# A change to a kernel

A Trainium2 kernel in raw Bass for eight cores. Each change is traced through the code before it is run; then its result is given, and at the end why.

## The inputs

The reference program's inputs, by name, type and shape, before any split over the cores:

~~~text
L0_attn_hidden_states: float32 [8, 2048, 1024]
L0_attn_Wq: float32 [256, 1024]
L0_attn_Wk: float32 [256, 1024]
L0_attn_Wv: float32 [1024, 1024]
L0_attn_Wo: float32 [1024, 1024]
L0_attn_g_weight: float32 [64]
L0_ffn_W1: float32 [4096, 1024]
L0_ffn_b1: float32 [4096]
L0_ffn_W2: float32 [1024, 4096]
L0_ffn_b2: float32 [1024]
~~~

## The kernel

This version passes the check below. Parts that the changes do not touch are left out, as marked.

~~~python
import contextlib
import math
import numpy as np
import concourse.bass as bass
import concourse.mybir as mybir
from concourse.bass_utils import run_bass_kernel_spmd
F32 = mybir.dt.float32
BF16 = mybir.dt.bfloat16
AF = mybir.ActivationFunctionType
ALU = mybir.AluOpType
AX = mybir.AxisListType.X
T = 2048
D = 1024
E = 64
FF = 4096
NT = 16
KD = 8
NI = 32
NJ = 32
# ... lines 20 to 22 left out
SBUF_BASE = 16512
EMPTIED_BY = {"q": "D", "k": "D", "qk": "D", "qg": "A", "qv": "AD", "s": "A",
# ... lines 25 to 31 stand in the diff
def turned_first(i):
    t = ln_tile(i - 1) if i else None
# ... lines 34 to 36 left out
def own_unit(n):
    if 16 <= n < 28:
        return ("kx", n)
    return ("v", n) if n % 16 == 15 else ("vk", n)
# ... lines 41 to 62 left out
    order = [("q", 0), ("k", 0), ("qg", 0)]
# ... lines 64 to 80 left out
UNITS = unit_table()
UID = {u: n for n, u in enumerate(UNITS)}
A_DONE = []
D_DONE = []
for _kind, _n in UNITS:
    A_DONE.append((A_DONE[-1] if A_DONE else 0) + ("A" in EMPTIED_BY[_kind]))
    D_DONE.append((D_DONE[-1] if D_DONE else 0) + ("D" in EMPTIED_BY[_kind]))
# ... lines 88 to 104 stand in the diff
for _n in range(2, 16):
    GP_LOADS[9 + _n] = GP_LOADS.get(9 + _n, []) + [_n]
# ... lines 107 to 109 left out
A1_SLOT = list(range(10, 26))
A1_DVE = list(range(6)) + list(range(6, 16, 2))
# ... lines 112 to 121 stand in the diff
    wqk_d = nc.dram_tensor("wqk", [2, 128, KD, 256], F32, kind="ExternalInput").ap()
    wv_d = nc.dram_tensor("wv", [2, KD, 128, 512], F32, kind="ExternalInput").ap()
    wo_d = nc.dram_tensor("wo", [KD, 2, 128, 512], F32, kind="ExternalInput").ap()
    g_d = nc.dram_tensor("g128", [128, 1], F32, kind="ExternalInput").ap()
    w1_d = nc.dram_tensor("w1r", [16, 4, 128, 512], F32, kind="ExternalInput").ap()
    b1_d = nc.dram_tensor("b1r", [128, 32], F32, kind="ExternalInput").ap()
    w2_d = nc.dram_tensor("w2r", [16, 4, 128, 512], F32, kind="ExternalInput").ap()
# ... lines 129 to 134 stand in the diff
    xnT = at("xnT", [128, NT, KD, 128], BF16, 0)
# ... lines 136 to 154 stand in the diff
    xr = at("xr", [128, 4, D], F32, 60)
    xn_tm = at("xn_tm", [128, 2, D], BF16, 200)
# ... lines 157 to 160 left out
    wo = at("wo_sb", [128, KD, D], BF16, 100)
# ... lines 162 to 185 left out
    C_G, C_EPS, C_BI, C_Z, C_O, C_J = 0, 1, 2, 3, 4, 12
    C_S1, C_S2, C_TH, C_T1, C_T1N, C_T2, C_T2N = 5, 6, 7, 8, 9, 10, 11
    C_A1, C_A2 = 16, 32
    C_B1 = 48
# ... lines 190 to 196 left out
    C_ONES = 256
    def cc(col, n=1):
        return consts[:, col:col + n]
    nc.const_aps.register(F32, 0.0, cc(C_Z))
    nc.const_aps.register(F32, 1.0, cc(C_O))
    pSS = nc.alloc_psum_tensor("pSS", [128, 1024], F32)
# ... lines 203 to 212 stand in the diff
    def banks(key):
        return (pSS, pW, pY)[PAIR_NO[UID[key]]][:]
    ctx = contextlib.ExitStack()
    def S(name):
        return ctx.enter_context(nc.semaphore(name))
    class Ring:
        def __init__(self, name, k):
            self.s = [S(f"{name}{n}") for n in range(k)]
        def inc(self, dma, i):
            dma.then_inc(self.s[i % len(self.s)], 16)
        def wait_done(self, e, i):
            e.wait_ge(self.s[i % len(self.s)], 16 * (i // len(self.s) + 1))
    dC = S("dC"); dB2 = S("dB2"); dX = Ring("dX", 4); dA2 = Ring("dA2", 2)
    dQK = [S("dQK0"), S("dQK1")]; dV0 = [S("dV0a"), S("dV0b")]; dV1 = [S("dV1a"), S("dV1b")]; dWO = S("dWO")
    dQS = S("dQS"); dQP = S("dQP"); dQR = S("dQR"); dYT = Ring("dYT", 2); dXS = Ring("dXS", 2)
    dRS = Ring("dRS", 3); dRL = Ring("dRL", 2); dO = Ring("dO", 2)
# ... lines 229 to 242 stand in the diff
    def unit_filled(e, key):
        e.wait_ge(pWU, UID[key] + 1)
    def unit_emptied(e, key):
        if "A" in EMPTIED_BY[key[0]]:
            e.wait_ge(aW, A_DONE[UID[key]])
        if "D" in EMPTIED_BY[key[0]]:
            e.wait_ge(dW, D_DONE[UID[key]])
# ... lines 250 to 253 left out
    def q_ready(e, B):
        unit_emptied(e, ("qk" if B else "q", B))
# ... lines 256 to 261 stand in the diff
        else:
            unit_emptied(e, ("t", t))
# ... lines 264 to 271 left out
    def sync_stream(e):
# ... lines 273 to 300 left out
        def res_out(c):
            unit_emptied(e, ("wo", 16 + c))
            dRS.inc(e.dma_start(out=res_scr[c * 128:(c + 1) * 128, :],
                                in_=rst[:, c % 3, :]), c)
# ... lines 305 to 310 left out
        for i in range(NI):
# ... lines 312 to 318 left out
                q_block(e, i // 4 + 1, range(8 - Q_SHARE), dQS)
                q_raw(i // 4 + 1)
# ... lines 321 to 337 stand in the diff
                                in_=res_scr[t * 128:(t + 1) * 128,
                                            dh * 512:(dh + 1) * 512]), n)
            if n >= 2:
                e.wait_ge(dRX, n - 1)
            dXS.inc(e.dma_start(out=xs[:, n % 2, :],
# ... lines 343 to 360 stand in the diff
        for n in (30, 31):
            dO.wait_done(e, n)
    def gp_stream(e):
# ... lines 364 to 392 left out
        def load(n):
            kind, u = LOADS[n]
            before = [m for m in range(n) if STG[m] == STG[n]]
            if before:
                was, wu = LOADS[before[-1]]
                if was == "a1" and wu in A1_DVE:
                    e.wait_ge(sA1D, A1_DVE.index(wu) + 1)
                elif was == "a1":
                    e.wait_ge(sA1, A1_ACT.index(wu) + 1)
                else:
                    e.wait_ge({"t1": sT1, "t2": sT2}[was], wu + 1)
# ... lines 404 to 409 stand in the diff
            e.affine_select(am, am, [[0, 8], [1, 128]], ALU.is_ge, 0.0, base=0,
# ... lines 411 to 421 left out
            if i == 10:
# ... lines 423 to 428 stand in the diff
        su = [0]
        def pub(ins):
            su[0] += 1
            ins.then_inc(sSU, 1)
        def fence():
            e.wait_ge(sSU, su[0])
        def ln_a(t):
            dX.wait_done(e, t)
            s6 = C_ST + 12 * (t % 2)
            e.bn_stats(cc(s6, 6), xr[:, t % 4, 0:512]).then_inc(sLB, 1)
            e.bn_stats(cc(s6 + 6, 6), xr[:, t % 4, 512:1024]).then_inc(sLB, 1)
            e.wait_ge(sLB, 2 * t + 2)
            e.bn_aggr(cc(C_MV + 2 * (t % 2), 2), cc(s6, 12)).then_inc(sLA, 1)
        def ln_b(t):
            e.wait_ge(sLS, t + 1)
            e.reciprocal(cc(C_RC + t % 2), cc(C_SD + t % 2)).then_inc(sLR, 1)
            if t >= T_PE + 2:
                unit_filled(e, ("t", t - 2))
            elif t >= 2:
                e.wait_ge(pT, t - 1)
            e.wait_ge(sLR, t + 1)
            e.tensor_scalar(xn_tm[:, t % 2, :], xr[:, t % 4, :],
                            cc(C_MV + 2 * (t % 2)), cc(C_RC + t % 2),
                            ALU.subtract, ALU.mult).then_inc(sXN, 1)
# ... lines 453 to 458 left out
        t2 = tio[:].rearrange("p a b -> p (a b)")
# ... lines 460 to 571 left out
        def square_sums(i):
            b = i % 2
            e.wait_ge(aYS, i + 1)
            e.tensor_reduce(cc(C_SS + 8 * b, 8),
                            ysq[:].rearrange("p (h f) -> p h f", h=8, f=E),
                            AX, ALU.add).then_inc(dRD, 1)
        def empty_wo(i):
            c = i - 16
            unit_filled(e, ("wo", i))
            if c >= 3:
                dRS.wait_done(e, c - 3)
            e.tensor_copy(rst[:, c % 3, :], banks(("wo", i))).then_inc(dW, 1)
        def abs_sum(key, col):
            load_done(e, key)
            e.tensor_reduce(cc(col), stg[:, STG[LID[key]], :], AX, ALU.add,
                            apply_absolute_value=True).then_inc(sA1D, 1)
        def sum_part(i):
            if i in A1_SLOT and A1_SLOT.index(i) in A1_DVE:
                n = A1_SLOT.index(i)
                abs_sum(("a1", n), C_A1 + n)
# ... lines 592 to 598 stand in the diff
            e.wait_ge(sTH, n + 1)
            e.tensor_scalar(cc(col), cc(C_TH), 0.5, None, ALU.mult).then_inc(sTC, 1)
            e.tensor_scalar(cc(col + 1), cc(C_TH), -0.5, None,
                            ALU.mult).then_inc(sTC, 1)
            e.wait_ge(sTC, 2 * n + 2)
        tern = [0]
        def ternary(dst, key, col, done, part=slice(0, 2048)):
            load_done(e, key)
            src = stg[:, STG[LID[key]], part]
            dst = dst[:, part]
            e.tensor_single_scalar(dst, src, cc(col + 1), ALU.is_lt).then_inc(sTA, 1)
            tern[0] += 1
            e.wait_ge(sTA, tern[0])
            last = e.scalar_tensor_tensor(dst, src, cc(col), dst, ALU.is_gt,
                                          ALU.subtract)
# ... lines 614 to 633 stand in the diff
            e.tensor_scalar(qblk[:, 0, h, :], qkT[:, 0, 0, :], hmask[:, h:h + 1], None,
# ... lines 635 to 638 left out
        for i in range(NI):
# ... lines 640 to 652 left out
            if i % 16 < 15:
                e.wait_ge(pU, updates(i))
# ... lines 655 to 685 left out
            if i == TH_SLOT - 1:
                e.wait_ge(sA1, len(A1_ACT))
                e.wait_ge(sA1D, len(A1_DVE))
                e.tensor_reduce(cc(C_S1), cc(C_A1, 16), AX, ALU.add).then_inc(sTR, 1)
            if i == TH_SLOT:
                unit_filled(e, ("th", 0))
                e.tensor_copy(cc(C_S1), bank(("th", 0))[:, 0:1]).then_inc(dW, 1)
                unit_emptied(e, ("th", 0))
# ... lines 694 to 729 stand in the diff
            dXS.wait_done(e, n)
# ... lines 731 to 742 stand in the diff
        def ln_sqrt(t):
            e.wait_ge(sLA, t + 1)
            e.activation(cc(C_SD + t % 2), cc(C_MV + 2 * (t % 2) + 1), AF.Sqrt,
                         bias=cc(C_EPS)).then_inc(sLS, 1)
        def empty_own(n):
            key = own_unit(n)
            unit_filled(e, key)
            if key[0] in ("vk", "v"):
                ins = e.copy(vk[:, n % 2, 0:512], bank(key))
            else:
                ins = e.copy(vk[:, n % 2, 512:1024], bank(key))
            ins.then_inc(aW, 1)
# ... lines 755 to 798 left out
        for i in range(NI):
# ... lines 800 to 816 left out
            if i % 16 < 15:
                e.wait_ge(pU, updates(i))
                e.mul(st0[:], pST[:, 0:512], 1.0 / 32).then_inc(aS0, 1)
# ... lines 820 to 827 left out
            e.wait_ge(pYD, i + 1)
# ... lines 829 to 832 left out
            if side_unit(i) is not None and side_unit(i)[0] != "qk":
# ... lines 834 to 845 stand in the diff
            for kd in range(KD):
                mm = e.matmul(dst, wqk[:, hf, kd, o:o + 128],
# ... lines 848 to 850 left out
        def proj_v(dst, n):
# ... lines 852 to 855 left out
            for kd in range(KD):
                mm = e.matmul(dst, xnT[:, c, kd, :], wv[:, hf, kd, :],
# ... lines 858 to 965 left out
        def y_within(i):
# ... lines 967 to 973 left out
            mm.then_inc(pYD, 1)
        def update(i):
            b = i % 2
            first = i % 16 == 0
# ... lines 978 to 983 left out
            for g in range(2):
                mm = e.matmul(pST[:, 512 + 256 * g:768 + 256 * g], kf1[:, b, g, :],
                              values(i)[:, 256 * g:256 * g + 256],
                              start=(first and g == 0), stop=True,
                              skip_group_check=True)
            mm.then_inc(pU, 1)
        def proj_out(i):
# ... lines 991 to 998 stand in the diff
            dYT.wait_done(e, i)
            e.wait_ge(sWOG, KD)
            for dh in range(2):
                for k in range(KD):
                    mm = e.matmul(bank(key, dh), yT[:, c, k, :],
                                  wo[:, k, 512 * dh:512 * dh + 512],
                                  start=(k == 0), stop=(k == KD - 1))
            mm.then_inc(pWU, 1)
        e.wait_ge(sSU, N_FIRST)
        for t in range(T_PE):
            turn(TURN[t][:], t).then_inc(pT, 1)
# ... lines 1010 to 1012 left out
        for i in range(NI):
# ... lines 1014 to 1044 left out
            if i == TH_SLOT:
                bank_free(e, ("th", 0))
# ... lines 1047 to 1111 stand in the diff
            block.tensor(ten_stream)
# ... lines 1113 to 1116 left out
def kernel(L0_attn_hidden_states, L0_attn_Wq, L0_attn_Wk, L0_attn_Wv,
           L0_attn_Wo, L0_attn_g_weight, L0_ffn_W1, L0_ffn_b1, L0_ffn_W2,
           L0_ffn_b2):
    def f32(a):
        return np.asarray(a, dtype=np.float32)
    def packed(a):
        return np.ascontiguousarray(a)
# ... lines 1124 to 1128 left out
    wo = packed(f32(L0_attn_Wo).T.reshape(KD, 128, 2, 512).transpose(0, 2, 1, 3))
    g128 = packed(np.tile(f32(L0_attn_g_weight), 2).reshape(128, 1))
    w1r = packed(f32(L0_ffn_W1).T.reshape(KD, 128, 16, 2, 128)
# ... lines 1132 to 1140 stand in the diff
              "b1r": b1r, "w2r": w2r, "b2r": b2r}
    in_maps = [dict(shared, x=packed(x[c])) for c in range(8)]
    res = run_bass_kernel_spmd(nc, in_maps, core_ids=list(range(8)))
# ... lines 1144 to 1146 left out
~~~

## The check

Each version is built for the chip and then run in the instruction-level simulator with its race detector on. The run must end, and the outputs must be finite and agree with the reference within bounds. A version can fail by a data race, a semaphore race, a deadlock, NaN or inf, wrong values, a read of memory that it has not written, or a refusal by the build. The simulator fills memory that was never written with NaN and refuses most reads of bytes that still belong to an earlier tile.

## Change 1, to the kernel above

~~~diff
--- before.py
+++ after.py
@@ -25,7 +25,6 @@
               "vk": "AD", "v": "A", "kx": "A", "q2": "A", "vv": "A", "v1": "A", "t": "A",
               "wo": "D", "th": "D"}
 TH_SLOT = 26
-TH2_J = 20
 def ln_tile(i):
     return {0: 5, 1: 6, 2: 8, 3: 9}.get(i, i + 7 if i <= 8 else None)
 LN_LATE = {0: 4, 2: 7, 4: 10}
@@ -88,17 +87,20 @@
 PAIR_NO = [(n - UID[("s", 31)]) % 2 for n in range(len(UNITS))]
 assert PAIR_NO[UID[("wo", 28)]] == 1
 PAIR_NO[UID[("wo", 29)]] = 1
-PAIR_NO[UID[("wo", 30)]] = 0
-PAIR_NO[UID[("wo", 31)]] = 2
+PAIR_NO[UID[("wo", 30)]] = 2
+PAIR_NO[UID[("wo", 31)]] = 1
 LAST_ON_PAIR = [max([m for m in range(n) if PAIR_NO[m] == PAIR_NO[n]], default=None)
                 for n in range(len(UNITS))]
-LOADS = [("a1", n) for n in range(16)] + [("t1", n) for n in range(13)]
-LOADS += [("t2", 0), ("t1", 13), ("t2", 1), ("t1", 14), ("t2", 2), ("t1", 15)]
+LOADS = [("a1", n) for n in range(16)] + [("t1", n) for n in range(11)]
+LOADS += [("t2", 0), ("t1", 11), ("t1", 12), ("t2", 1), ("t1", 13), ("t1", 14),
+          ("t2", 2), ("t1", 15)]
 LOADS += [("t2", n) for n in range(3, 16)]
 LID = {x: n for n, x in enumerate(LOADS)}
 STG = [n % 2 for n in range(len(LOADS))]
-STG[LID[("t2", 14)]] = 1
-STG[LID[("t2", 15)]] = 1
+for _n in range(11, 16):
+    STG[LID[("t1", _n)]] = 0
+for _n in range(16):
+    STG[LID[("t2", _n)]] = 1 if _n < 3 else (_n + 1) % 2
 ORD = [STG[:n + 1].count(STG[n]) for n in range(len(LOADS))]
 GP_Q = {3: 1, 6: 2, 10: 3, 14: 4, 18: 5, 22: 6, 26: 7}
 GP_LOADS = {8: [0, 1], 25: [16], 26: [17], 30: [18]}
@@ -112,10 +114,54 @@
 A1_ACT = list(range(7, 16, 2))
 def updates(i):
     return i + 1 if i < 15 else i
-def pair_of(g):
-    if g < 4:
-        return ("SS", "ST", "ST", "W")[g]
-    return ("SS", "ST", "W", "Y")[g % 4]
+NU = 16
+NG = 2 * NU
+PRODUCTS = ("P1", "P5", "P4", "P6", "P2", "P3", "P7")
+def up_order():
+    order = []
+    for g in range(NG):
+        for name in PRODUCTS:
+            if name != "P4":
+                order.append((g, name))
+            elif g >= 2:
+                order.append((g - 1, "P4"))
+        if g == 0:
+            order.append((0, "P4"))
+    return order + [(NG - 1, "P4")]
+UP_NO = {x: n + 1 for n, x in enumerate(up_order())}
+DOWN_NO = {}
+for _q in (0, 1):
+    for _b in ("C11", "C12", "C21", "C22"):
+        DOWN_NO[(_q, _b)] = len(DOWN_NO) + 1
+for _q in range(2, 8):
+    for _b in ("P1", "P5", "P6", "P2", "P7", "P3", "P4"):
+        DOWN_NO[(_q, _b)] = len(DOWN_NO) + 1
+OUT = []
+for _q in range(8):
+    _a, _b = 8 * (_q // 4) + _q % 4, 8 * (_q // 4) + 4 + _q % 4
+    if _q < 2:
+        OUT += [("C11", _a, 0), ("C12", _a, 1), ("C21", _b, 0), ("C22", _b, 1)]
+    else:
+        OUT += [("C11", _a, 0), ("C22", _b, 1), ("C12", _a, 1), ("C21", _b, 0)]
+def out_no(q, name):
+    return 4 * q + [x[0] for x in OUT[4 * q:4 * q + 4]].index(name)
+LAST_OF = {"C11": "P2", "C22": "P7", "C12": "P3", "C21": "P4"}
+ROW_SUMS = {}
+for _k in range(4):
+    ROW_SUMS[10 + _k] = [("T1", 0, _k)]
+    ROW_SUMS[14 + _k] = [("T2", 0, _k), ("T1", 1, _k)]
+    ROW_SUMS[18 + _k] = [("T4", 0, _k), ("T2", 1, _k)]
+    ROW_SUMS[22 + _k] = [("T4", 1, _k), ("T3", 0, _k)]
+ROW_SUMS[14] = [("T2", 0, 0)]
+ROW_SUMS[31] = [("T3", 1, _k) for _k in range(4)]
+ROW_SUMS[26] = [("T1", 1, 0), ("T2", 1, 0), ("T4", 1, 0)]
+ROW_SUMS[18] = [("T4", 0, 0)]
+ROW_SUMS[22] = [("T3", 0, 0)]
+ROW_NO = {}
+for _i in sorted(ROW_SUMS):
+    for _x in ROW_SUMS[_i]:
+        ROW_NO[_x] = len(ROW_NO) + 1
+assert len(ROW_NO) == 32
 def build_program():
     nc = bass.Bass("TRN2", target_bir_lowering=False)
     x_d = nc.dram_tensor("x", [T, D], F32, kind="ExternalInput").ap()
@@ -129,6 +175,7 @@
     b2_d = nc.dram_tensor("b2r", [1, D], F32, kind="ExternalInput").ap()
     out_d = nc.dram_tensor("out", [T, D], F32, kind="ExternalOutput").ap()
     res_scr = nc.dram_tensor("res_scr", [T, D], F32, kind="Internal").ap()
+    h_scr = nc.dram_tensor("h_scr", [NJ, 128, 4, 256], BF16, kind="Internal").ap()
     def at(name, shape, dt, off_kb):
         return nc.alloc_sbuf_tensor_at(name, shape, dt,
                                        offset=SBUF_BASE + int(off_kb * KB))
@@ -136,19 +183,32 @@
     stg = at("stg", [128, 2, 2048], F32, 32)
     consts = at("consts", [128, 384], F32, 204)
     b2bc = at("b2bc", [128, D], BF16, 205.5)
-    w1t = at("w1t", [128, 6, KD, 128], BF16, 48)
-    hT = at("hT", [128, NJ, T], BF16, 76)
-    w2t = ([at(f"w2t{u}", [128, 4, 512], BF16, 60 + 4 * u) for u in range(4)]
-           + [at("w2t4", [128, 4, 512], BF16, 52),
-              at("w2t5", [128, 4, 512], BF16, 56),
-              at("w2t6", [128, 4, 512], BF16, 48)]
-           + [at(f"w2t{7 + u}", [128, 4, 512], BF16, 4 * u) for u in range(7)]
-           + [at("w2t14", [128, 4, 512], BF16, 64)]
-           + [at("w2t15", [128, 4, 512], BF16, 60)])
-    stg2 = at("stg2", [128, 2, 2048], F32, 188)
-    xs = at("xs", [128, 2, 512], F32, 28)
-    res = at("res", [128, 2, 512], F32, 32)
-    osb = at("osb", [128, 2, 512], F32, 36)
+    w1c = [at(f"w1c{n}", [128, 7, 512], BF16, kb) for n, kb in enumerate((52, 92, 64))]
+    tx = {("T1", 0): at("tx10", [128, 4, 4, 128], BF16, 60),
+          ("T2", 0): at("tx20", [128, 4, 4, 128], BF16, 76),
+          ("T4", 0): at("tx40", [128, 4, 4, 128], BF16, 200),
+          ("T1", 1): at("tx11", [128, 4, 4, 128], BF16, 84),
+          ("T2", 1): at("tx21", [128, 4, 4, 128], BF16, 88),
+          ("T4", 1): at("tx41", [128, 4, 4, 128], BF16, 48)}
+    hP = [at("hP0", [128, 4, 16, 2, 128], BF16, 148),
+          at("hP1", [128, 4, 16, 2, 128], BF16, 116)]
+    hst = at("hst", [128, 2, 1024], BF16, 80)
+    s5 = at("s5", [128, 2, 512], F32, 180)
+    u2 = at("u2", [128, 2, 512], F32, 184)
+    stg2 = at("stg2", [128, 2, 2048], F32, 100)
+    w2r_at = (188, 192, 196, 72, 100, 104, 108, 112, 76, 84, 88, 92, 96, 64, 68, 80)
+    wr = [at(f"wr{u}", [128, 4, 512], BF16, kb) for u, kb in enumerate(w2r_at)]
+    tw = {"T1": at("tw1", [128, 16, 512], BF16, 0),
+          "T2": at("tw2", [128, 16, 512], BF16, 16),
+          "T4": at("tw4", [128, 16, 512], BF16, 48)}
+    hS = {"S1": at("hS1", [128, 16, 128], BF16, 200),
+          "S2": at("hS2", [128, 16, 128], BF16, 184),
+          "S4": at("hS4", [128, 16, 128], BF16, 32)}
+    ds5 = at("ds5", [128, 512], F32, 180)
+    du2 = at("du2", [128, 512], F32, 182)
+    xs = at("xs", [128, 2, 512], F32, 36)
+    res = at("res", [128, 2, 512], F32, 40)
+    osb = at("osb", [128, 2, 512], F32, 44)
     rst = at("rst", [128, 3, D], F32, 64)
     wqk = at("wqk_sb", [128, 2, KD, 256], BF16, 76)
     wv = at("wv_sb", [128, 2, KD, 512], BF16, 84)
@@ -203,10 +263,22 @@
     pST = nc.alloc_psum_tensor("pST", [128, 1024], F32)
     pY = nc.alloc_psum_tensor("pY", [128, 1024], F32)
     pW = nc.alloc_psum_tensor("pW", [128, 1024], F32)
-    PAIR = {"SS": pSS, "ST": pST, "Y": pY, "W": pW}
-    def out_bank(n):
-        t = (pSS, pSS, pST, pST, pW, pW, pY, pY)[n % 8]
-        return t[:, 512 * (n % 2):512 * (n % 2) + 512]
+    def set_of(g):
+        return (pSS, pST) if g == 0 or g % 2 else (pW, pY)
+    def set_before(g):
+        return {0: None, 1: 0, 2: None}.get(g, g - 2)
+    def up_bank(g, name):
+        v, w = set_of(g)
+        return {"C11": v[:, 0:512], "C12": v[:, 512:1024],
+                "C21": w[:, 0:512], "C22": w[:, 512:1024]}[name]
+    def down_bank(q, name):
+        v, w = (pSS, pST) if q % 2 else (pW, pY)
+        return {"C11": v[:, 0:512], "C12": v[:, 512:1024],
+                "C21": w[:, 0:512], "C22": w[:, 512:1024]}[name]
+    def h_part(q, u, par, half):
+        return hP[u // 8][:, q % 4, 2 * (u % 8) + par, half, :]
+    def h_parts(q, jh, par, half):
+        return hP[jh][:, q % 4, par:16:2, half, :]
     def bank(key, half=0):
         t = (pSS, pW, pY)[PAIR_NO[UID[key]]]
         return t[:, 512 * half:512 * half + 512]
@@ -229,14 +301,20 @@
     dL = [S("dL0"), S("dL1")]
     sIO = S("sIO"); gMK = S("gMK"); sMS = S("sMS"); sSU = S("sSU")
     sLB = S("sLB"); sLA = S("sLA"); sLS = S("sLS"); sLR = S("sLR"); sXN = S("sXN")
-    pWU = S("pWU"); pYD = S("pYD"); pU = S("pU"); pH = S("pH")
-    pTH = S("pTH"); pO = S("pO"); pT = S("pT")
+    pWU = S("pWU"); pYD = S("pYD"); pU = S("pU")
+    pTH = S("pTH"); pT = S("pT"); pP = S("pP"); pD = S("pD")
     aT = S("aT"); aW = S("aW"); aYS = S("aYS"); aRS = S("aRS"); aS0 = S("aS0")
-    sA1 = S("sA1"); sA1D = S("sA1D"); sA2 = S("sA2"); aG = S("aG")
+    sA1 = S("sA1"); sA1D = S("sA1D"); sA2 = [S("sA2a"), S("sA2d")]; aG = S("aG")
+    aSD = S("aSD"); aS5 = S("aS5"); aU2 = S("aU2")
+    aDS = S("aDS"); aD5 = S("aD5"); aDU = S("aDU")
     dQM = S("dQM"); dW = S("dW"); dKF = S("dKF"); dRD = S("dRD"); dRC = S("dRC")
     dNM = S("dNM"); dS1 = S("dS1"); sTR = S("sTR"); sTH = S("sTH"); sTC = S("sTC")
     sWOG = S("sWOG"); sT1 = S("sT1"); sT2 = S("sT2"); sTA = S("sTA")
-    dRB = S("dRB"); dRX = S("dRX"); dOE = S("dOE")
+    dRB = S("dRB"); dRX = S("dRX"); dOE = S("dOE"); dRU = S("dRU")
+    dC12 = S("dC12"); dC22 = S("dC22"); gX = S("gX")
+    sWA = S("sWA"); sWS = S("sWS"); sTW = S("sTW"); sTWA = S("sTWA"); sHA = S("sHA")
+    sH = {"S1": S("sH1"), "S2": S("sH2"), "S3": S("sH3"), "S4": S("sH4")}
+    dHS = [S("dHS0"), S("dHS1")]; dHL = Ring("dHL", 2)
     def load_done(e, key):
         n = LID[key]
         e.wait_ge(dL[STG[n]], 16 * ORD[n])
@@ -256,6 +334,12 @@
     def k_ready(e, B):
         unit_emptied(e, ("qk" if B else "k", B))
     TURN = (pW, pSS, pST, pY)
+    def product(e, g, name):
+        e.wait_ge(pP, UP_NO[(g, name)])
+    def down_product(e, q, name):
+        e.wait_ge(pD, DOWN_NO[(q, name)])
+    def evicted(e, q, name):
+        e.wait_ge(dOE, out_no(q, name) + 1)
     def turned(e, t):
         if t < T_PE:
             e.wait_ge(aT, t + 1)
@@ -321,17 +405,30 @@
             if i >= 19:
                 res_out(i - 19)
         y_out(31)
-        dYT.wait_done(e, 31)
-        for n in range(16):
-            if n < 3:
-                res_out(13 + n)
+        for c in (13, 14, 15):
+            res_out(c)
+        def a2_in(n):
             if n >= 2:
-                e.wait_ge(sA2, n - 1)
+                e.wait_ge(sA2[n % 2], n // 2)
+            else:
+                unit_filled(e, ("wo", 31))
             dA2.inc(e.dma_start(
                 out=stg2[:, n % 2, :].rearrange("p (m f) -> p m f", m=4, f=512),
                 in_=w2_d[n].rearrange("m p f -> p m f")), n)
+        def spill(u):
+            for par in range(2):
+                e.wait_ge(aG, 2 * (2 * u + 1) + 1 + par)
+                e.dma_start(out=h_scr[2 * u + par].rearrange("p k x -> p (k x)"),
+                            in_=hst[:, par, :]).then_inc(dHS[par], 16)
+        a2_in(0)
+        a2_in(1)
+        for u in range(NU):
+            spill(u)
+            for n in (2 * u + 2, 2 * u + 3):
+                if n < 16:
+                    a2_in(n)
         def res_in(n):
-            t, dh = (n % 16), n // 16
+            name, t, dh = OUT[n]
             if n >= 2:
                 e.wait_ge(dOE, n - 1)
             dRL.inc(e.dma_start(out=res[:, n % 2, :],
@@ -343,18 +440,29 @@
                                 in_=x_d[t * 128:(t + 1) * 128,
                                         dh * 512:(dh + 1) * 512]), n)
         def final_out(n):
-            t, dh = (n % 16), n // 16
+            name, t, dh = OUT[n]
             e.wait_ge(dOE, n + 1)
             dO.inc(e.dma_start(out=out_d[t * 128:(t + 1) * 128,
                                          dh * 512:(dh + 1) * 512],
                                in_=osb[:, n % 2, :]), n)
-        e.wait_ge(sT2, 14)
+        def h_in(q):
+            for jh in range(2):
+                dHL.inc(e.dma_start(
+                    out=hP[jh][:, q % 4, :, :, :].rearrange("p j h t -> p j (h t)"),
+                    in_=h_scr[16 * jh:16 * jh + 16, :, q % 4, :].rearrange(
+                        "j p x -> p j x")), 2 * (q - 4) + jh)
+        e.wait_ge(sT2, 16)
         for c in (13, 14, 15):
             dRS.wait_done(e, c)
-        e.wait_ge(pH, 2 * NJ)
+        for par in range(2):
+            e.wait_ge(dHS[par], 16 * NU)
         res_in(0)
         res_in(1)
         for n in range(32):
+            if n in (0, 4, 12, 16):
+                q = {0: 0, 4: 1, 12: 2, 16: 3}[n]
+                down_product(e, q, "C22" if q < 2 else "P4")
+                h_in(q + 4)
             final_out(n)
             if n + 2 < 32:
                 res_in(n + 2)
@@ -404,6 +512,36 @@
             src = w1_d[u] if kind in ("a1", "t1") else w2_d[u]
             e.dma_start(out=stg[:, STG[n], :].rearrange("p (m f) -> p m f", m=4, f=512),
                         in_=src.rearrange("m p f -> p m f")).then_inc(dL[STG[n]], 16)
+        def row_sum(name, p, k):
+            a, b = 8 * p + k, 8 * p + 4 + k
+            if name == "T1":
+                if k == 0:
+                    for t in range(8 * p, 8 * p + 8):
+                        turned(e, t)
+                    unit_filled(e, ("qk", 3) if p == 0 else own_unit(15))
+                ins = e.tensor_tensor(tx[("T1", p)][:, k, :, :], xnT[:, b, 0:4, :],
+                                      xnT[:, a, 0:4, :], ALU.subtract)
+            elif name == "T2":
+                e.wait_ge(gX, ROW_NO[("T1", p, k)])
+                ins = e.tensor_tensor(tx[("T2", p)][:, k, :, :], xnT[:, b, 4:8, :],
+                                      tx[("T1", p)][:, k, :, :], ALU.subtract)
+            elif name == "T4":
+                e.wait_ge(gX, ROW_NO[("T2", p, k)])
+                if p == 0:
+                    unit_filled(e, ("t", 15))
+                else:
+                    e.wait_ge(pYD, 20)
+                ins = e.tensor_tensor(tx[("T4", p)][:, k, :, :], xnT[:, a, 4:8, :],
+                                      tx[("T2", p)][:, k, :, :], ALU.subtract)
+            else:
+                e.wait_ge(gX, ROW_NO[("T1", p, k)])
+                if p == 0:
+                    unit_filled(e, ("qk", 5))
+                else:
+                    unit_filled(e, own_unit(31))
+                ins = e.tensor_tensor(xnT[:, b, 0:4, :], xnT[:, b, 4:8, :],
+                                      xnT[:, b, 0:4, :], ALU.subtract)
+            ins.then_inc(gX, 1)
         for i in range(NI):
             am = Am[:, i % 2, :, :]
             unit_emptied(e, ("s", i))
@@ -423,6 +561,8 @@
                 e.dma_start(out=b2bc[:], in_=b2_d.broadcast_to([128, D])).then_inc(dB2, 16)
             for n in GP_LOADS.get(i, []):
                 load(n)
+            for name, p, k in ROW_SUMS.get(i, []):
+                row_sum(name, p, k)
         for n in range(19, len(LOADS)):
             load(n)
     def vec_stream(e):
@@ -592,7 +732,7 @@
         def abs_sum2(n):
             dA2.wait_done(e, n)
             e.tensor_reduce(cc(C_A2 + n), stg2[:, n % 2, :], AX, ALU.add,
-                            apply_absolute_value=True).then_inc(sA2, 1)
+                            apply_absolute_value=True).then_inc(sA2[1], 1)
         def threshold(src, n, col):
             e.tensor_scalar(cc(C_TH), src, 1.0 / (FF * D), 1e-8, ALU.mult,
                             ALU.max).then_inc(sTH, 1)
@@ -614,20 +754,51 @@
             if part.stop == 2048:
                 last.then_inc(done, 1)
         def ternary1(u, part=slice(0, 2048)):
-            if u >= 3:
-                e.wait_ge(pH, 4 * (u - 2))
-            s = (2 * u) % 6
-            ternary(w1t[:, s:s + 2, :, :].rearrange("p s k f -> p (s k f)"),
-                    ("t1", u), C_T1, sT1, part)
-        def ternary2(u):
-            if u == 0:
+            if u == 1:
+                unit_filled(e, own_unit(31))
+            if u == 2:
                 for c in (13, 14, 15):
                     dRS.wait_done(e, c)
-            if u >= 4:
-                e.wait_ge(pH, {4: 56, 5: 60}.get(u, 64))
-            if u >= 14:
-                e.wait_ge(pO, 16)
-            ternary(w2t[u][:].rearrange("p j f -> p (j f)"), ("t2", u), C_T2, sT2)
+            if u >= 3:
+                product(e, 2 * (u - 3) + 1, "P4")
+            ternary(w1c[u % 3][:, 0:4, :].rearrange("p m f -> p (m f)"),
+                    ("t1", u), C_T1, sT1, part)
+        def sums1(u):
+            w = w1c[u % 3]
+            e.wait_ge(sT1, u + 1)
+            e.tensor_tensor(w[:, 4, :], w[:, 2, :], w[:, 3, :], ALU.add).then_inc(sWA, 1)
+            e.wait_ge(sWA, 2 * u + 1)
+            e.tensor_tensor(w[:, 5, :], w[:, 4, :], w[:, 0, :],
+                            ALU.subtract).then_inc(sWA, 1)
+            e.tensor_tensor(w[:, 2, :], w[:, 0, :], w[:, 2, :], ALU.subtract)
+            e.wait_ge(sWA, 2 * u + 2)
+            e.tensor_tensor(w[:, 6, :], w[:, 1, :], w[:, 5, :],
+                            ALU.subtract).then_inc(sWS, 1)
+        def ternary2(u, part=slice(0, 2048)):
+            if u == 3:
+                for c in (13, 14, 15):
+                    dRS.wait_done(e, c)
+            if 4 <= u < 8:
+                e.wait_ge(sA2[0], 8)
+            if u >= 8:
+                product(e, NG - 1, "P4")
+            if u == 15:
+                for par in range(2):
+                    e.wait_ge(dHS[par], 16 * NU)
+            ternary(wr[u][:].rearrange("p j f -> p (j f)"), ("t2", u), C_T2, sT2, part)
+        def add12(g):
+            product(e, g, "P3")
+            e.wait_ge(aU2, g + 1)
+            b = up_bank(g, "C12")
+            e.tensor_tensor(b, b, u2[:, g % 2, :], ALU.add).then_inc(dC12, 1)
+        def add22(g):
+            product(e, g, "P7")
+            e.wait_ge(aS5, g + 1)
+            m = set_before(g)
+            if m is not None:
+                e.wait_ge(aG, 2 * m + 2)
+            e.tensor_tensor(up_bank(g, "C22"), up_bank(g, "C21"), s5[:, g % 2, :],
+                            ALU.add).then_inc(dC22, 1)
         empty_first("q", 0)
         q_ready(e, 0)
         for h in range(8):
@@ -694,36 +865,93 @@
                 threshold(cc(C_S1), 0, C_T1)
             if i in (28, 29):
                 ternary1(0, slice(1024 * (i - 28), 1024 * (i - 27)))
-            if i in (30, 31):
-                ternary1(1, slice(1024 * (i - 30), 1024 * (i - 29)))
+            if i == 30:
+                sums1(0)
         rms_and_scale(31)
+        ternary1(1)
+        add12(0)
+        add22(0)
+        sums1(1)
         for i in (29, 30, 31):
             empty_wo(i)
-        ternary1(2)
-        for u in range(3, 11):
-            ternary1(u)
-            abs_sum2(2 * (u - 3))
-            abs_sum2(2 * (u - 3) + 1)
-        ternary1(11)
-        e.wait_ge(sA2, 16)
-        e.tensor_reduce(cc(C_S2), cc(C_A2, 16), AX, ALU.add).then_inc(sTR, 1)
-        e.wait_ge(pTH, 1)
-        threshold(PAIR[pair_of(2 * TH2_J)][:, 0:1], 1, C_T2)
-        ternary1(12)
-        ternary2(0)
-        ternary1(13)
-        ternary2(1)
-        ternary1(14)
-        ternary2(2)
-        ternary1(15)
-        for u in range(3, 14):
+        first, second = slice(0, 1024), slice(1024, 2048)
+        for g in range(1, NG):
+            add12(g)
+            add22(g)
+            if g % 2 and g <= 27:
+                ternary1((g + 3) // 2)
+            elif g <= 28:
+                sums1(g // 2 + 1)
+            if g % 2 == 0 and 2 <= g <= 16:
+                abs_sum2(g - 1)
+            if g == 17:
+                e.wait_ge(sA2[0], 8)
+                e.wait_ge(sA2[1], 8)
+                e.tensor_reduce(cc(C_S2), cc(C_A2, 16), AX, ALU.add).then_inc(sTR, 1)
+            if g == 18:
+                e.wait_ge(pTH, 1)
+                threshold(up_bank(18, "C22")[:, 0:1], 1, C_T2)
+            if g in (18, 22, 26):
+                ternary2((g - 18) // 4, first)
+            if g in (20, 24, 28):
+                ternary2((g - 20) // 4, second)
+            if 28 <= g < 31:
+                ternary2(g - 25, first)
+            if 29 <= g:
+                ternary2(g - 26, second)
+        for u in range(6, NU):
             ternary2(u)
+        def sums2(u, name):
+            t1, t2, t4 = (tw[k][:, u, :] for k in ("T1", "T2", "T4"))
+            w = wr[u]
+            if name == "T1":
+                e.wait_ge(sT2, u + 1)
+                e.tensor_tensor(t1, w[:, 1, :], w[:, 0, :], ALU.subtract).then_inc(sTWA, 1)
+            elif name == "T2":
+                e.wait_ge(sTWA, u + 1)
+                e.tensor_tensor(t2, w[:, 3, :], t1, ALU.subtract).then_inc(sTW, 1)
+            elif name == "T3":
+                e.tensor_tensor(w[:, 1, :], w[:, 3, :], w[:, 1, :],
+                                ALU.subtract).then_inc(sTW, 1)
+            else:
+                e.tensor_tensor(t4, w[:, 2, :], t2, ALU.subtract).then_inc(sTW, 1)
+        hs = [0]
+        def own_sum(ins):
+            hs[0] += 1
+            ins.then_inc(sHA, 1)
+        def sums_h(q, name):
+            if q >= 4:
+                for jh in range(2):
+                    dHL.wait_done(e, 2 * (q - 4) + jh)
+            if q > 2:
+                down_product(e, q - 1, {"S1": "P5", "S2": "P6", "S4": "P3",
+                                        "S3": "P6"}[name])
+            e.wait_ge(sHA, hs[0])
+            for jh in range(2):
+                a11, a12 = (h_parts(q, jh, par, 0) for par in range(2))
+                a21, a22 = (h_parts(q, jh, par, 1) for par in range(2))
+                s1, s2, s4 = (hS[k][:, 8 * jh:8 * jh + 8, :] for k in ("S1", "S2", "S4"))
+                if name == "S1":
+                    ins = e.tensor_tensor(s1, a21, a22, ALU.add)
+                elif name == "S2":
+                    ins = e.tensor_tensor(s2, s1, a11, ALU.subtract)
+                elif name == "S3":
+                    ins = e.tensor_tensor(a21, a11, a21, ALU.subtract)
+                else:
+                    ins = e.tensor_tensor(s4, a12, s2, ALU.subtract)
+                own_sum(ins)
+            e.wait_ge(sHA, hs[0])
+            e.sem_inc(sH[name], 1)
+        for u in range(NU):
+            sums2(u, "T1")
+        for u in range(NU):
+            sums2(u, "T2")
+        for name in ("S1", "S2", "S3", "S4"):
+            sums_h(2, name)
         e.wait_ge(dB2, 16)
-        for n in range(32):
-            dh = n // 16
-            if n == 16:
-                ternary2(14)
-                ternary2(15)
+        def out_part(n):
+            q = n // 4
+            name, t, dh = OUT[n]
             dRL.wait_done(e, n)
             e.tensor_tensor(res[:, n % 2, :], res[:, n % 2, :],
                             b2bc[:, dh * 512:dh * 512 + 512], ALU.add).then_inc(dRB, 1)
@@ -731,12 +959,41 @@
             e.wait_ge(dRB, n + 1)
             e.tensor_tensor(res[:, n % 2, :], res[:, n % 2, :], xs[:, n % 2, :],
                             ALU.add).then_inc(dRX, 1)
-            e.wait_ge(pO, n + 1)
+            e.wait_ge(dRX, n + 1)
+            if q >= 2 and name == "C22":
+                e.wait_ge(aD5, q - 1)
+                e.tensor_tensor(res[:, n % 2, :], res[:, n % 2, :], ds5[:],
+                                ALU.add).then_inc(dRU, 1)
+                e.wait_ge(dRU, 2 * (q - 2) + 1)
+            if q >= 2 and name == "C12":
+                e.wait_ge(aDU, q - 1)
+                e.tensor_tensor(res[:, n % 2, :], res[:, n % 2, :], du2[:],
+                                ALU.add).then_inc(dRU, 1)
+                e.wait_ge(dRU, 2 * (q - 2) + 2)
+            down_product(e, q, name if q < 2 else LAST_OF[name])
             if n >= 2:
                 dO.wait_done(e, n - 2)
-            e.wait_ge(dRX, n + 1)
-            e.tensor_tensor(osb[:, n % 2, :], out_bank(n), res[:, n % 2, :],
+            src = "C21" if q >= 2 and name == "C22" else name
+            e.tensor_tensor(osb[:, n % 2, :], down_bank(q, src), res[:, n % 2, :],
                             ALU.add).then_inc(dOE, 1)
+        for n in range(8):
+            out_part(n)
+        for u in range(NU):
+            sums2(u, "T3")
+        for u in range(NU):
+            sums2(u, "T4")
+        for q in range(2, 8):
+            more = q + 1 < 8
+            if more:
+                sums_h(q + 1, "S1")
+                sums_h(q + 1, "S2")
+                sums_h(q + 1, "S3")
+            out_part(4 * q)
+            out_part(4 * q + 1)
+            out_part(4 * q + 2)
+            if more:
+                sums_h(q + 1, "S4")
+            out_part(4 * q + 3)
     def sca_stream(e):
         e.wait_ge(sSU, 4)
         e.activation(cc(C_J), cc(C_Z), AF.Sqrt)
@@ -834,12 +1091,72 @@
                 empty_side(side_unit(i))
         rms_sqrt(31)
         e.wait_ge(dC, 32)
-        for j in range(NJ):
-            for p in range(2):
-                g = 2 * j + p
-                e.wait_ge(pH, g + 1)
-                e.activation(hT[:, j, 1024 * p:1024 * p + 1024], PAIR[pair_of(g)][:],
-                             AF.Gelu, bias=cc(C_B1 + j)).then_inc(aG, 1)
+        def seed(g):
+            product(e, g, "P1")
+            if g == 2:
+                unit_emptied(e, ("wo", 30))
+            elif g:
+                e.wait_ge(aG, 2 * set_before(g) + 2)
+            e.copy(up_bank(g, "C21"), up_bank(g, "C11")).then_inc(aSD, 1)
+        def keep5(g):
+            product(e, g, "P5")
+            if g >= 2:
+                e.wait_ge(dC22, g - 1)
+            e.copy(s5[:, g % 2, :], up_bank(g, "C12")).then_inc(aS5, 1)
+        def keep_u2(g):
+            product(e, g, "P6")
+            if g >= 2:
+                e.wait_ge(dC12, g - 1)
+            e.copy(u2[:, g % 2, :], up_bank(g, "C21")).then_inc(aU2, 1)
+        def gelu(g, par):
+            u, p = g // 2, g % 2
+            j = 2 * u + par
+            if par:
+                product(e, g, "P4")
+                e.wait_ge(dC22, g + 1)
+            else:
+                e.wait_ge(dC12, g + 1)
+            if p and u:
+                e.wait_ge(dHS[par], 16 * u)
+            if p:
+                dst = hst[:, par, :].rearrange("p (k h t) -> p h k t", k=4, h=2, t=128)
+            else:
+                dst = hP[j // 16][:, :, j % 16, :, :].rearrange("p k h t -> p h k t")
+            e.activation(dst, set_of(g)[par][:].rearrange("p (h k t) -> p h k t",
+                                                          h=2, k=4, t=128),
+                         AF.Gelu, bias=cc(C_B1 + j)).then_inc(aG, 1)
+        def abs_sum2(n):
+            dA2.wait_done(e, n)
+            buf = stg2[:, n % 2, :]
+            e.activation(buf, buf, AF.Abs, accum_out=cc(C_A2 + n)).then_inc(sA2[0], 1)
+        for g in range(NG):
+            seed(g)
+            keep5(g)
+            if g >= 2:
+                gelu(g - 1, 1)
+            keep_u2(g)
+            if g % 2 and g <= 15:
+                abs_sum2(g - 1)
+            gelu(g, 0)
+            if g == 0:
+                gelu(0, 1)
+        gelu(NG - 1, 1)
+        for q in range(2, 8):
+            down_product(e, q, "P1")
+            evicted(e, q - 2, "C21")
+            e.copy(down_bank(q, "C21"), down_bank(q, "C11")).then_inc(aDS, 1)
+            down_product(e, q, "P5")
+            if q > 2:
+                evicted(e, q - 1, "C22")
+            else:
+                e.wait_ge(dC22, NG)
+            e.copy(ds5[:], down_bank(q, "C12")).then_inc(aD5, 1)
+            down_product(e, q, "P6")
+            if q > 2:
+                evicted(e, q - 1, "C12")
+            else:
+                e.wait_ge(dC22, NG)
+            e.copy(du2[:], down_bank(q, "C21")).then_inc(aDU, 1)
     def ten_stream(e):
         def proj_q_or_k(dst, B, o):
             hf, t0 = B // 4, 4 * (B % 4)
@@ -991,8 +1308,6 @@
             key = ("wo", i)
             c = i - 16
             if i == 30:
-                e.wait_ge(aG, 1)
-            elif i == 31:
                 e.wait_ge(dNM, 32)
             else:
                 bank_free(e, key)
@@ -1047,65 +1362,127 @@
                 e.wait_ge(sTR, 1)
                 e.matmul(bank(("th", 0))[:, 0:1], consts[:, C_ONES:C_ONES + 128],
                          cc(C_S1), start=True, stop=True).then_inc(pWU, 1)
-        def up(j):
-            e.wait_ge(sT1, j // 2 + 1)
-            for p in range(2):
-                g = 2 * j + p
+        def up(g, name):
+            u, p = g // 2, g % 2
+            m = set_before(g)
+            if name == "P1":
+                e.wait_ge(sT1, u + 1)
                 if g == 0:
                     unit_emptied(e, ("s", 31))
                 elif g == 2:
-                    e.wait_ge(aG, 2)
-                elif g in (3, 4, 7):
-                    unit_emptied(e, ("wo", {3: 29, 4: 30, 7: 31}[g]))
-                elif g >= 5:
-                    e.wait_ge(aG, g - (2 if g < 7 else 3))
-                ps = PAIR[pair_of(g)]
-                if j == TH2_J and p == 0:
+                    unit_emptied(e, ("wo", 31))
+                else:
+                    e.wait_ge(aG, 2 * m + 1)
+                if g == 18:
+                    e.wait_ge(aG, 2 * m + 2)
                     e.wait_ge(sTR, 2)
-                    e.matmul(ps[:, 0:1], consts[:, C_ONES:C_ONES + 128], cc(C_S2),
+                    e.matmul(up_bank(g, "C22")[:, 0:1],
+                             consts[:, C_ONES:C_ONES + 128], cc(C_S2),
                              start=True, stop=True).then_inc(pTH, 1)
-                    e.wait_ge(sTH, 2)
-                for half in range(2):
-                    tb = 2 * p + half
-                    for kd in range(KD):
-                        mm = e.matmul(ps[:, 512 * half:512 * half + 512],
-                                      w1t[:, j % 6, kd, :],
-                                      xnT[:, 4 * tb:4 * tb + 4, kd, :],
-                                      start=(kd == 0), stop=(kd == KD - 1))
-                mm.then_inc(pH, 1)
-        up(0)
-        proj_out(29)
-        proj_out(30)
-        up(1)
-        proj_out(31)
-        for j in range(2, NJ):
-            up(j)
-        def down_free(n):
-            if n < 8:
-                e.wait_ge(aG, 61 + n // 2)
-            else:
-                e.wait_ge(dOE, n - 7)
-        def down(n, j):
-            t, dh = n % 16, n // 16
-            return e.matmul(out_bank(n), hT[:, j, 128 * t:128 * t + 128],
-                            w2t[8 * dh + j // 4][:, j % 4, :],
-                            start=(j == 0), stop=(j == NJ - 1))
-        for dh in range(2):
-            n0 = 16 * dh
-            for j in range(NJ):
-                if j % 4 == 0:
-                    e.wait_ge(sT2, 8 * dh + j // 4 + 1)
-                for n in range(n0, n0 + 8):
-                    if j == 0:
-                        down_free(n)
-                    mm = down(n, j)
-                    if j == NJ - 1:
-                        mm.then_inc(pO, 1)
-            for n in range(n0 + 8, n0 + 16):
-                down_free(n)
-                for j in range(NJ):
-                    mm = down(n, j)
-                mm.then_inc(pO, 1)
+            elif name == "P5":
+                e.wait_ge(sWS, u + 1)
+                if g == 0:
+                    e.wait_ge(gX, ROW_NO[("T3", 0, 3)])
+                elif g == 1:
+                    e.wait_ge(gX, 32)
+            elif name == "P4":
+                e.wait_ge(dC22, g + 1)
+            elif name == "P6":
+                e.wait_ge(aSD, g + 1)
+            elif name == "P3":
+                e.wait_ge(aS5, g + 1)
+            elif name == "P7":
+                e.wait_ge(aU2, g + 1)
+            dst = up_bank(g, {"P1": "C11", "P2": "C11", "P5": "C12", "P3": "C12",
+                              "P6": "C21", "P7": "C21", "P4": "C21"}[name])
+            blk = {"P1": 0, "P2": 1, "P3": 6, "P4": 3, "P5": 4, "P6": 5, "P7": 2}[name]
+            a, b = slice(8 * p, 8 * p + 4), slice(8 * p + 4, 8 * p + 8)
+            for kd in range(4):
+                if name == "P1":
+                    rows = xnT[:, a, kd, :]
+                elif name == "P2":
+                    rows = xnT[:, a, 4 + kd, :]
+                elif name == "P3":
+                    rows = xnT[:, b, 4 + kd, :]
+                elif name == "P7":
+                    rows = xnT[:, b, kd, :]
+                else:
+                    rows = tx[({"P5": "T1", "P6": "T2", "P4": "T4"}[name], p)][:, :, kd, :]
+                mm = e.matmul(dst, w1c[u % 3][:, blk, 128 * kd:128 * kd + 128], rows,
+                              start=(kd == 0 and name in ("P1", "P5")),
+                              stop=(kd == 3), skip_group_check=True)
+            mm.then_inc(pP, 1)
+        for g in range(NG):
+            for name in PRODUCTS:
+                if name != "P4":
+                    up(g, name)
+                elif g >= 2:
+                    up(g - 1, "P4")
+            if g == 0:
+                proj_out(29)
+                up(0, "P4")
+                proj_out(30)
+                proj_out(31)
+        up(NG - 1, "P4")
+        for blk in range(4):
+            for q in range(2):
+                for u in range(4 * blk, 4 * blk + 4):
+                    e.wait_ge(sT2, u + 1)
+                    if u == 0:
+                        e.wait_ge(aG, 2 * NG - 2 + 2 * q)
+                    for par in range(2):
+                        for half in range(2):
+                            for dh in range(2):
+                                name = (("C11", "C12"), ("C21", "C22"))[half][dh]
+                                mm = e.matmul(down_bank(q, name),
+                                              h_part(q, u, par, half),
+                                              wr[u][:, 2 * par + dh, :],
+                                              start=(u == 0 and par == 0),
+                                              stop=(u == NU - 1 and par == 1),
+                                              skip_group_check=True)
+                                if u == NU - 1 and par == 1:
+                                    mm.then_inc(pD, 1)
+        def down(q, name):
+            if name == "P1":
+                evicted(e, q - 2, "C11")
+                if q >= 4:
+                    for jh in range(2):
+                        dHL.wait_done(e, 2 * (q - 4) + jh)
+            elif name == "P5":
+                evicted(e, q - 2, "C12")
+                e.wait_ge(sH["S1"], q - 1)
+            elif name == "P6":
+                e.wait_ge(aDS, q - 1)
+                e.wait_ge(sH["S2"], q - 1)
+            elif name == "P7":
+                e.wait_ge(aDU, q - 1)
+                e.wait_ge(sH["S3"], q - 1)
+            elif name == "P3":
+                e.wait_ge(aD5, q - 1)
+                e.wait_ge(sH["S4"], q - 1)
+            elif name == "P4":
+                evicted(e, q, "C22")
+            dst = down_bank(q, {"P1": "C11", "P2": "C11", "P5": "C12", "P3": "C12",
+                                "P6": "C21", "P7": "C21", "P4": "C21"}[name])
+            for u in range(NU):
+                if q == 2 and name in ("P6", "P7", "P4"):
+                    e.wait_ge(sTW, u + 1 + {"P6": 0, "P7": 16, "P4": 32}[name])
+                elif q == 2 and name == "P5":
+                    e.wait_ge(sTWA, u + 1)
+                cols = {"P1": wr[u][:, 0, :], "P2": wr[u][:, 2, :], "P3": wr[u][:, 3, :],
+                        "P7": wr[u][:, 1, :], "P5": tw["T1"][:, u, :],
+                        "P6": tw["T2"][:, u, :], "P4": tw["T4"][:, u, :]}[name]
+                rows = {"P1": h_part(q, u, 0, 0), "P2": h_part(q, u, 1, 0),
+                        "P4": h_part(q, u, 1, 1), "P7": h_part(q, u, 0, 1),
+                        "P5": hS["S1"][:, u, :], "P6": hS["S2"][:, u, :],
+                        "P3": hS["S4"][:, u, :]}[name]
+                mm = e.matmul(dst, rows, cols,
+                              start=(u == 0 and name in ("P1", "P5")),
+                              stop=(u == NU - 1), skip_group_check=True)
+            mm.then_inc(pD, 1)
+        for q in range(2, 8):
+            for name in ("P1", "P5", "P6", "P2", "P7", "P3", "P4"):
+                down(q, name)
     with ctx:
         with nc.Block() as block:
             block.sync(sync_stream)
@@ -1132,9 +1509,8 @@
                  .transpose(2, 1, 3, 0, 4).reshape(16, 128, 4, 512)
                  .transpose(0, 2, 1, 3))
     b1r = packed(f32(L0_ffn_b1).reshape(32, 128).T)
-    w2r = packed(f32(L0_ffn_W2).T.reshape(8, 4, 128, 2, 512)
-                 .transpose(3, 0, 2, 1, 4).reshape(16, 128, 4, 512)
-                 .transpose(0, 2, 1, 3))
+    w2r = packed(f32(L0_ffn_W2).T.reshape(16, 2, 128, 2, 512)
+                 .transpose(0, 1, 3, 2, 4).reshape(16, 4, 128, 512))
     b2r = packed(f32(L0_ffn_b2).reshape(1, D))
     nc = build_program()
     shared = {"wqk": wqk, "wv": wv, "wo": wo, "g128": g128, "w1r": w1r,
~~~

### Trace

1. Diff in order.
 - TH2_J goes. wo 30 moves to pair 2 (pY), wo 31 to pair 1 (pW). LOADS and STG are reordered.
 - Tables for a seven-product scheme: UP_NO, DOWN_NO, OUT, ROW_SUMS, ROW_NO.
 - SBUF: w1c, tx, hP, hst, s5, u2, stg2, wr, tw, hS, ds5, du2, xs, res, osb. DRAM: h_scr.
 - PSUM: sets (pSS,pST) and (pW,pY), split in banks C11, C12, C21, C22.
 - Semaphores pP, pD, aSD, aS5, aU2, dC12, dC22, gX, sW*, sH*, dHS, dHL; sA2 is split in two.
 - sync: a2_in, spill, h_in. gpsimd: row_sum. vector: sums1, add12, add22, sums2, sums_h, out_part. scalar: seed, keep5, keep_u2, gelu, abs_sum2. tensor: up, down. Host: w2r layout.

2. Product counting. Per g the order is P1, P5, P4 of g-1 (for g >= 2), P6, P2, P3, P7; (0,P4) follows g=0 and (31,P4) ends. `up_order` gives the same order as the tensor loop, so `UP_NO` fits `mm.then_inc(pP, 1)`. Gelu counts: gelu(0,0)=1, gelu(0,1)=2, gelu(1,0)=3, gelu(1,1)=4, so gelu(g,par) is 2g+par+1. P1 waits `2 * m + 1`, and spill waits `2 * (2 * u + 1) + 1 + par`. These agree.

3. Set handover. g=0 and g=1 both use pSS,pST; P1(1) waits aG 1, seed(1) waits aG 2, add22(1) waits aG 2. g=2 takes pW,pY: P1 waits wo 31 emptied, seed waits wo 30 emptied, and add22(2) waits for P7(2), which TensorE issues after that P1. Closed.

4. Does P6 add onto the seed? P6 has no start, and the Trainium skill (PSUM) says that ScalarE writes leave has_written alone while a matmul adds only where the bit is set. For pY the proj_out(30) matmuls write all 512 columns of that bank, and no later start in the up phase touches C21. For pST the bits come from the updates, part of which is left out. The printed half writes all columns of its bank.

5. Algebra. Blocks 0 to 3 are A11, A12, A21, A22. sums1 makes 4 = A21+A22, 5 = S1-A11, 2 = A11-A21, 6 = A12-S2. Rows: T1 = B12-B11, T2 = B22-T1, T4 = B21-T2, T3 = B22-B12. Then C11 = P1+P2, C12 = P1+P6+P5+P3, C22 = P1+P6+P7+P5, C21 = P1+P6+P7+P4. C12 accumulates P5 then P3, and add12 adds u2 = P1+P6. add22 writes C21 (before P4) + s5. Correct.

6. sums1 hazards. Block 2 is overwritten only after `e.wait_ge(sWA, 2 * u + 1)`, so its first reader is done. sWA advances by two per unit; sWS follows the last sum on VectorE's FIFO. Closed.

7. Loads. t2 0 needs t1 9 (g=15); t1 11 needs t1 10 (g=17); t2 1 needs t2 0 (g=20) and is read at g=22; t2 2 needs t2 1 (g=24), read at g=26; t1 15 needs t1 14 (g=25), read at g=27; t2 3 needs t1 15 (g=27), read at g=28. No circle. sA2: scalar takes n=0,2..14 at odd g up to 15, vector takes 1,3..15 at even g; 8 each, as the waits ask.

8. Row sums. Is T1 of p=1 guarded? The wait `own_unit(15)` sits under `if k == 0`, but `ROW_SUMS[26]` holds ("T1",1,0) while ("T1",1,1) stays at slot 15. tx11 at 84 KiB lies on wv[:,0]. At slot 15 the queue has waited `unit_emptied(e, ("s", i))`, which covers v 15 only if that unit precedes s 15. The unit order is left out. In favour: pSS is freed for up by s 31 alone and wo 28 has odd distance, which fits an own unit before s. A data race is possible but not shown.

9. Second threshold. In P1 of g=18 the tensor engine waits `sTR` 2 and writes the column sum:
`e.matmul(up_bank(g, "C22")[:, 0:1], ...).then_inc(pTH, 1)`. up_bank(18,"C22") is pY[:, 512:1024], so the sum is in pY column 512. Who touches this bank before the reader? The vector loop at g=18 runs `add12(18)`, then `add22(18)`, then
`if g == 18: e.wait_ge(pTH, 1)` and `threshold(up_bank(18, "C22")[:, 0:1], 1, C_T2)`.
add22(18) waits for P7(18), after the sum matmul in PE order, and writes `up_bank(g, "C22")`, all 512 columns, column 0 included. VectorE is FIFO, and add22(18) precedes the threshold in program order. The sum is therefore overwritten before it is read, on every schedule.

10. Could an earlier copy save it? threshold takes src directly, `e.tensor_scalar(cc(C_TH), src, 1.0 / (FF * D), 1e-8, ...)`; no line copies the column between P1(18) and add22(18). The earlier version read its bank before any up-product reused it, since PE waited `e.wait_ge(sTH, 2)`; that wait has gone with the old block.

11. Effect. src becomes one pre-activation per partition, a number of moderate size, instead of the sum of |W2| over 4194304 elements. Divided by 4194304 and floored at 1e-8 it gives a threshold near zero, not the same in all partitions. C_T2 and its negative are then near zero, so nearly every W2 weight becomes +1 or -1 where the reference makes those below half the mean magnitude zero. All 16 W2 units use it. The values stay finite.

12. Does the read race with anything? PE's matmul is ordered through pTH; add22(18) is covered by the sWA waits of sums1(10), which stand between it and the threshold; the next write of C22 in that set is add22(20), behind the threshold's own sTH wait. gelu(18,1) reads the same bank as the threshold, two reads by two engines; the skill's PSUM page counts read against read as a collision on the chip, but neither writes, so the values are not at issue here. Whether the simulator reports it is not shown.

13. Down phase. DOWN_NO for q<2 counts C11, C12, C21, C22, as the last loop does; P1 of q=2 waits evicted(0,"C11"), and DVE makes sums_h(2) before out_part. hS1 at 200 KiB replaces tx40 after the last P4. wr15 at 80 KiB waits both dHS. The host layout gives blocks 2*par+dh, as `wr[u][:, 2 * par + dh, :]` reads. No cycle found.

14. Weighing. The certain fault is step 9: the W2 sum is overwritten by add22(18) before the threshold reads it, which gives finite wrong output. The data race of step 8 rests on hidden unit order, as do the hidden occupants of 52-60 and 148-180 KiB. The forecast is wrong values.

Verdict before the run: it gives wrong values (chance of passing: 4 in 100).

### Result

The version failed with a data race.

~~~text
PsumBankConflict: PSUM bank conflict (core 0): Activation READ(pY) and the earlier DVE READ(pY) both use PSUM bank 5, partitions 0-31, and nothing orders them: the earlier instruction is DVE instruction #576 and engine Activation is only synchronized with DVE instructions through #571.
Prior Instruction I-6666 : DVE TensorScalarPtr out=[dt.float32@consts_45_set+7:[[384, 128], [1, 1]]] in=[dt.float32@pY_set+512:[[1024, 128], [1, 1]], 0.0000002384185791015625, 0.00000001] op0=AluOpType.mult reverse0=False op1=AluOpType.max reverse1=False apply_transpose=False is_tensor_scalar_addr=False is_scalar_tensor_tensor=False is_tensor_tensor_scan=False negate_second_output=False  update:S[sTH]++1
Current Instruction I-8313 : ACT Activation out=[dt.bfloat16@hP1_57_set+768:[[16384, 128], [128, 2], [4096, 4], [1, 128]]] in=[dt.float32@pY_set:[[1024, 128], [1, 1024]], dt.float32@consts_45_set+67:[[384, 128], [1, 1]], 1, 0] func=ActivationFunctionType.Gelu  update:S[aG]++1
~~~

## Trying a fix

Steps 12 and 9. DVE #576 is the `threshold` read of `pY+512`; I-8313 is `gelu(18, 1)`, whose `dC22` wait comes from the earlier `add22(18)`, so DVE is known only through #571. Moving the read before `add12(18)` orders it and also saves the sum from being overwritten.

~~~diff
--- before.py
+++ after.py
@@ -877,4 +877,7 @@
         first, second = slice(0, 1024), slice(1024, 2048)
         for g in range(1, NG):
+            if g == 18:
+                e.wait_ge(pTH, 1)
+                threshold(up_bank(18, "C22")[:, 0:1], 1, C_T2)
             add12(g)
             add22(g)
@@ -889,7 +892,4 @@
                 e.wait_ge(sA2[1], 8)
                 e.tensor_reduce(cc(C_S2), cc(C_A2, 16), AX, ALU.add).then_inc(sTR, 1)
-            if g == 18:
-                e.wait_ge(pTH, 1)
-                threshold(up_bank(18, "C22")[:, 0:1], 1, C_T2)
             if g in (18, 22, 26):
                 ternary2((g - 18) // 4, first)
~~~

`gelu(18, 1)` waits for `dC22` 19, now signalled after the threshold read, and `add22(18)` overwrites column 0 only later. The new early wait closes no circle: the sum matmul needs `sTR` 2 from g=17 and `aG` 34, both independent of `add12(18)`. Semaphore counts and space stay unchanged. The remaining risk is a fault after g=18 that the stop hid, in the down phase, or the accuracy of the bf16 sums. Chance of passing: 83 in 100.

The patched version passed the check.

The run confirms that the early read clears the reported conflict and that the outputs meet their bounds; the patched version was not run on a chip. The patch cures the fault: `threshold` reads the sum before `add22(18)` overwrites it, and `dC22` 19 now stands for both. The early `pTH` wait asks for nothing that `add12(18)` did not ask for already: it waits for P3(18), which TensorE issues after the sum matmul. The seven-product scheme stays whole.

## Why change 1 failed

A semaphore count raised by a compute instruction vouches for that instruction and for the compute instructions that precede it on its engine's in-order queue, never for a read issued later. Two engines that touch one PSUM bank in the same 32-partition quadrant need such an order even when both only read.

Before the change the order came through TensorE: it waited `e.wait_ge(sTH, 2)` before the products of that pair, and the gelu waited for those products through `pH`. The change dropped that wait.

The PSUM page of the Trainium skill counts a ScalarE read against a VectorE read on one bank and quadrant as a collision, mostly with wrong data, so a chip is exposed if the two overlap in time.

The trace in hindsight. Step 12 met the very pair and let it go: "the values are not at issue here. Whether the simulator reports it is not shown." The skill page that it cites also says that colliding readers mostly get wrong data, so the first half does not hold on a chip where the two overlap. What was left unchecked is order. The step listed the next write of the bank, add22(20), and did not look for a wait that orders the reader it named next. The race detector stopped the run at that pair before values were compared, so step 14 ranked the wrong fault first.

Step 9's overwrite is real by the code, but the failing run stopped before showing it. The patched version does not have it.

Step 8's suspicion concerns lines that the patched version keeps, and its run reports no race there.

To carry over. When a side value is parked in a PSUM bank that another engine will read, list every read and write of that bank, in the same quadrants, by the other engines and find a wait, direct or through a third engine, that orders each one, reads against reads included, since the skill page counts those as collisions.
